# A change to a kernel

A Trainium2 kernel in Tile for eight cores. Each change is traced through the code before it is run; then its result is given, and at the end why.

## The inputs

From the reference program:

~~~python
kernel_name = 'mk_adj_resnorm_d2_adj_r2_6a0649'
~~~

The reference program's inputs, by name, type and shape, before any split over the cores:

~~~text
x: bfloat16 [2048, 256]
adj: bfloat16 [2048, 2048]
L1_gnn_W_sa: bfloat16 [256, 256]
L1_gnn_a_sa: bfloat16 [1, 512]
L1_gnn_W_gcnb: bfloat16 [256, 256]
L1_gnn_b_gcnb: bfloat16 [256]
L1_gnn_Wa: bfloat16 [1, 512]
L1_gnn_ba: bfloat16 [1]
L1_gnn_Wb: bfloat16 [1, 512]
L1_gnn_bb: bfloat16 [1]
~~~

## The kernel

This version passes the check below.

~~~python
from concourse import bass, mybir
from concourse.libnrt import PhysicalAddress, get_dma_mask_from_physical, logical_to_physical_core_id
F32 = mybir.dt.float32
BF16 = mybir.dt.bfloat16
ALU = mybir.AluOpType
ACT = mybir.ActivationFunctionType
ENG = mybir.EngineType
PSUM = bass.MemoryType.PSUM
GROUPS = [list(range(8))]
BIG = 1e30
D = 256
PIECES = ((0, 0, 64), (0, 64, 128), (1, 0, 64), (1, 64, 128))
def input_shard_spec():
    return {"adj": (("core_a", "core_b", "hbm"), None)}
def kernel(tc, ins, outs):
    nc = tc.nc
    x, adj = ins["x"], ins["adj"]
    W_sa, a_sa = ins["L1_gnn_W_sa"], ins["L1_gnn_a_sa"]
    W_g, b_g = ins["L1_gnn_W_gcnb"], ins["L1_gnn_b_gcnb"]
    Wa, ba, Wb, bb = ins["L1_gnn_Wa"], ins["L1_gnn_ba"], ins["L1_gnn_Wb"], ins["L1_gnn_bb"]
    out = outs[0]
    V, S, G, T = nc.vector, nc.scalar, nc.gpsimd, nc.tensor
    AX = mybir.AxisListType.X
    with tc.tile_pool(name="c", bufs=1) as cp, tc.tile_pool(name="w", bufs=2) as wp, tc.tile_pool(
        name="ps", bufs=1, space=PSUM
    ) as pp, tc.manual_schedule(engines={ENG.PE, ENG.DVE, ENG.Activation, ENG.SP, ENG.Pool}):
        a0c = [cp.tile([128, 512], BF16, name=f"a0c{c}") for c in range(4)]
        a1h = [cp.tile([128, 1024], BF16, name=f"a1h{c}") for c in range(2)]
        a_nat = [[a[:] for a in a0c], [a1h[c // 2][:, (c % 2) * 512 : (c % 2 + 1) * 512] for c in range(4)]]
        m_nat = [[cp.tile([128, 512], BF16, name=f"m_nat{t}{c}") for c in range(4)] for t in range(2)]
        x_sb = [cp.tile([128, 4, 257], BF16, name=f"x_sb{c}") for c in range(4)]
        x_loc = cp.tile([128, 2, D], BF16, name="x_loc")
        wsa = cp.tile([128, 2, D], BF16, name="wsa")
        wsaT = cp.tile([128, 2, D], BF16, name="wsaT")
        wg = cp.tile([128, 2, 258], BF16, name="wg")
        wr2 = cp.tile([128, 2, 2], BF16, name="wr2")
        bg_row = cp.tile([1, 258], BF16, name="bg_row")
        a_row = cp.tile([1, 512], BF16, name="a_row")
        a_rep = cp.tile([128, 4, 128], BF16, name="a_rep")
        ones_m = cp.tile([128, 128], BF16, name="ones_m")
        ident = cp.tile([128, 128], BF16, name="ident")
        eps = cp.tile([128, 2], F32, name="eps")
        NH = cp.tile([128, 1], F32, name="NH")
        warm = cp.tile([128, 512], BF16, name="warm")
        dummy = cp.tile([128, 1], F32, name="dummy")
        at = cp.tile([128, 16, 256], BF16, name="at")
        nt = cp.tile([128, 16, 256], BF16, name="nt")
        edge = cp.tile([128, 16, 256], BF16, name="edge")
        eraw = cp.tile([128, 4, 2, 256], BF16, name="eraw")
        sl_sb = cp.tile([128, 256], F32, name="sl_sb")
        et = cp.tile([128, 16, 256], BF16, name="et")
        x1p = [cp.tile([128, 258], BF16, name=f"x1p{t}") for t in range(2)]
        x1a = [cp.tile([128, 8, 130], BF16, name=f"x1a{t}") for t in range(2)]
        x1b = [cp.tile([128, 8, 128], BF16, name=f"x1b{t}") for t in range(2)]
        x1t = cp.tile([128, 2, 256], BF16, name="x1t")
        sr = [cp.tile([128, 8, 1], F32, name=f"sr{t}") for t in range(2)]
        msr = [cp.tile([128, 3, 8], F32, name=f"msr{t}") for t in range(2)]
        kmul = cp.tile([128, 3, 8], F32, name="kmul")
        th = cp.tile([128, 2, 2], F32, name="th")
        sg = cp.tile([128, 2, 2], F32, name="sg")
        isg = cp.tile([128, 2], F32, name="isg")
        den = cp.tile([128, 2], F32, name="den")
        ca = cp.tile([128, 2], F32, name="ca")
        wl_rep = cp.tile([128, 2, 128], BF16, name="wl_rep")
        pe = cp.tile([128, 2], F32, name="pe")
        uA = cp.tile([128, 2, 256], BF16, name="uA")
        hp = [cp.tile([128, 258], BF16, name=f"hp{t}") for t in range(2)]
        hg = [cp.tile([128, 8, 258], BF16, name=f"hg{t}") for t in range(2)]
        o_loc = [cp.tile([128, D], BF16, name=f"o_loc{t}") for t in range(2)]
        og = [cp.tile([128, 8, D], BF16, name=f"og{t}") for t in range(2)]
        V.memset(warm[:], 0.0)
        for c in range(4):
            V.memset(x_sb[c][:, :, 256:257], 1.0)
        V.memset(eps[:], 1e-5)
        V.memset(NH[:], -0.5)
        for i, v in enumerate((-1.0, 1.0 / 0.99, -0.01)):
            V.memset(kmul[:, i, :], v)
        for t in range(2):
            V.memset(hp[t][:, 256:258], 1.0)
        V.memset(og[1][:], 0.0)
        xv = x.rearrange("(c q p) d -> c p q d", p=128, q=4)
        def load_a0(eng, c):
            eng.dma_start(a_nat[0][c], adj[0:128, c * 512 : (c + 1) * 512])
        def load_a1(eng, c):
            eng.dma_start(a1h[c][:], adj[128:256, c * 1024 : (c + 1) * 1024])
        def load_x(eng, c):
            eng.dma_start(x_sb[c][:, :, 0:256], xv[c])
        load_a0(nc.sync, 0)
        load_a0(S, 2)
        load_a0(nc.sync, 1)
        load_a0(S, 3)
        S.activation(dummy[:], eps[:, 0:1], ACT.Sqrt)
        load_a1(nc.sync, 0)
        load_a1(nc.sync, 1)
        load_x(nc.sync, 0)
        load_x(nc.sync, 1)
        nc.sync.dma_start(wsa[:], W_sa.rearrange("(k p) d -> p k d", p=128))
        load_x(nc.sync, 2)
        load_x(nc.sync, 3)
        pid = nc.sync.partition_id()
        nc.sync.dma_start(x_loc[:], x[bass.ds(pid * 256, 256), :].rearrange("(t p) d -> p t d", t=2))
        G.dma_start(a_row[:], a_sa[:, :])
        G.memset(ident[:], 1.0)
        G.affine_select(
            out=ident[:], in_=ident[:], pattern=[[1, 128]], compare_op=ALU.is_equal, fill=0.0, base=0,
            channel_multiplier=-1,
        )
        G.memset(ones_m[:], 1.0)
        G.memset(og[0][:], 0.0)
        coll = tc.collective(
            replica_groups=GROUPS,
            shared_outs=[x1a[0][:], x1b[0][:], x1a[1][:], x1b[1][:], hg[0][:], hg[1][:], og[0][:], og[1][:]], sems=10,
        )
        cc = coll.__enter__()
        nc.sync.dma_start(wg[:, :, 0:256], W_g.rearrange("(k p) d -> p k d", p=128))
        with nc.allow_non_contiguous_dma(reason="tiny"):
            for n, W in ((0, Wa), (1, Wb)):
                wv = W.rearrange("o (h k p) -> (o p) h k", p=128, k=2)
                nc.sync.dma_start(wg[:, :, 256 + n], wv[:, 0, :])
                nc.sync.dma_start(wr2[:, :, n], wv[:, 1, :])
            nc.sync.dma_start(bg_row[:, 0:256], b_g.rearrange("(o n) -> o n", o=1))
            nc.sync.dma_start(bg_row[:, 256:257], ba.rearrange("(o n) -> o n", o=1))
            nc.sync.dma_start(bg_row[:, 257:258], bb.rearrange("(o n) -> o n", o=1))
        def bank(name, n, dt=F32):
            return pp.tile([128, 512], dt, name=name, tag=f"b{n}")
        def warmup(n, w):
            for _ in range(n):
                T.matmul(w, warm[:, 0:128], warm[:, 0 : w.shape[-1]], start=True, stop=True, skip_group_check=True)
        trs, trs_at = {}, {}
        def a_tr(t, g, n, eng=S):
            tr = bank(f"tr{t}{g}", n)
            trs[t, g] = tr
            for q in range(4):
                T.matmul(
                    tr[:, q * 128 : (q + 1) * 128], a_nat[t][g][:, q * 128 : (q + 1) * 128], ident[:],
                    start=(q == 0), stop=(q == 3), skip_group_check=True,
                )
            js, sl = slice(4 * g, 4 * g + 4), slice(t * 128, (t + 1) * 128)
            trs_at[t, g] = lambda e: (e.copy if e is S else e.tensor_copy)(
                at[:, js, sl], tr[:].rearrange("p (q i) -> p q i", q=4)
            )
            if eng is not None:
                trs_at[t, g](eng)
        def m_tr(t, g, eng):
            tr = trs[t, g]
            for q in range(4):
                T.matmul(
                    tr[:, q * 128 : (q + 1) * 128], m_nat[t][g][:, q * 128 : (q + 1) * 128], dg[t][:],
                    start=False, stop=(q == 3), skip_group_check=True,
                )
            js, sl = slice(4 * g, 4 * g + 4), slice(t * 128, (t + 1) * 128)
            src = tr[:].rearrange("p (q i) -> p q i", q=4)
            if eng is S:
                S.copy(nt[:, js, sl], src)
            else:
                V.tensor_copy(nt[:, js, sl], src)
        def mm1(t, g):
            for q in range(4):
                j = 4 * g + q
                T.matmul(
                    acc[t][:, 0:257], nt[:, j, t * 128 : (t + 1) * 128], x_sb[g][:, q, :],
                    start=(j == 0), stop=(j == 15),
                )
        cn = [cp.tile([128, 4], F32, name=f"cn{t}") for t in range(2)]
        dg = [cp.tile([128, 128], BF16, name=f"dg{t}") for t in range(2)]
        rr = [cp.tile([128, 1], F32, name=f"rr{t}") for t in range(2)]
        def count(t, c):
            V.tensor_scalar(
                out=m_nat[t][c][:], in0=a_nat[t][c], scalar1=0.0, scalar2=0.0, op0=ALU.is_gt, op1=ALU.add,
                accum_out=cn[t][:, c : c + 1],
            )
        def ratio(t):
            cj = wp.tile([128, 4], F32, name="cj")
            cm = wp.tile([128, 1], F32, name="cm")
            V.tensor_scalar(
                out=cj[:], in0=cn[t][:], scalar1=2.5e-25, scalar2=0.0, op0=ALU.max, op1=ALU.add, accum_out=cm[:]
            )
            G.tensor_tensor(out=rr[t][:], in0=cm[:], in1=NH[:], op=ALU.pow)
        def diag(t):
            V.tensor_scalar(out=dg[t][:], in0=ident[:], scalar1=rr[t][:], scalar2=None, op0=ALU.mult)
        def big(t, g, eng=V):
            js, sl = slice(4 * g, 4 * g + 4), slice(t * 128, (t + 1) * 128)
            if g >= 2:
                eng.tensor_scalar(
                    out=edge[:, js, sl], in0=at[:, js, sl], scalar1=0.0, scalar2=None, op0=ALU.not_equal
                )
            else:
                eng.tensor_scalar(
                    out=edge[:, js, sl], in0=at[:, js, sl], scalar1=0.0, scalar2=BIG, op0=ALU.is_equal, op1=ALU.mult
                )
        def ln1(t, fill=()):
            fill = list(fill)
            w = wp.tile([128, D], F32, name="w")
            deg = acc[t][:, 256:257]
            V.scalar_tensor_tensor(
                out=w[:], in0=x_loc[:, t, :], scalar=deg, in1=acc[t][:, 0:256], op0=ALU.mult, op1=ALU.add
            )
            e2 = wp.tile([128, 1], F32, name="e2")
            V.tensor_scalar(out=e2[:], in0=deg, scalar1=deg, scalar2=1e-5, op0=ALU.mult, op1=ALU.mult)
            st = wp.tile([128, 6], F32, name="st")
            mv = wp.tile([128, 2], F32, name="mv")
            V.bn_stats(out=st[:], in_=w[:])
            if fill:
                fill.pop(0)()
            V.bn_aggr(out=mv[:], in_=st[:])
            sd = wp.tile([128, 1], F32, name="sd")
            S.activation(sd[:], mv[:, 1:2], ACT.Sqrt, bias=e2[:])
            dot = wp.tile([128, 1], F32, name="dot")
            junk = wp.tile([128, D], F32, name="junk")
            V.scalar_tensor_tensor(
                out=junk[:], in0=w[:], scalar=mv[:, 0:1], in1=mi[:, 0:256], op0=ALU.subtract, op1=ALU.mult,
                accum_out=dot[:],
            )
            rs = wp.tile([128, 1], F32, name="rs")
            V.reciprocal(rs[:], sd[:])
            def high():
                V.tensor_scalar(out=x1p[t][:, 0:1], in0=dot[:], scalar1=rs[:], scalar2=None, op0=ALU.mult)
            if t == 0:
                high()
            V.tensor_scalar(
                out=x1p[t][:, 2:258], in0=w[:], scalar1=mv[:, 0:1], scalar2=rs[:], op0=ALU.subtract, op1=ALU.mult
            )
            if t == 1:
                high()
            V.scalar_tensor_tensor(
                out=x1p[t][:, 1:2], in0=dot[:], scalar=rs[:], in1=x1p[t][:, 0:1], op0=ALU.mult, op1=ALU.subtract
            )
        incs = {}
        def send(s, dst, src):
            incs[s] = incs.get(s, 0) + cc.remote_dma_broadcast_einops(
                dst, src, remote_sem=cc.sems[s], repeat="R p f -> S p R f"
            )
        def left_a(t):
            sl = slice(t * 128, (t + 1) * 128)
            tx = bank("tx", 5 if t == 0 else 4, BF16)
            for k in range(2):
                T.transpose(tx[:, k * 128 : (k + 1) * 128], x1p[t][:, 2 + k * 128 : 130 + k * 128], ident[:])
            (S.copy if t == 0 else V.tensor_copy)(x1t[:, :, sl], tx[:, 0:256].rearrange("p (k i) -> p k i", k=2))
        def left_b(t):
            for k in range(2):
                T.matmul(
                    sl_ps[:, t * 128 : (t + 1) * 128], wl_rep[:, k, :], x1t[:, k, t * 128 : (t + 1) * 128],
                    start=(k == 0), stop=(k == 1), skip_group_check=True,
                )
        def left_c(t):
            S.copy(sl_sb[:, t * 128 : (t + 1) * 128], sl_ps[:, t * 128 : (t + 1) * 128])
        wps = bank("wps", 0)
        warmup(4, wps[:])
        warmup(1, wps[:, 0:128])
        arp = bank("arp", 0)
        for g in (0, 2, 1, 3):
            a_tr(0, g, 1 + g)
            count(0, g)
        ratio(0)
        for b in range(4):
            T.matmul(
                arp[:, b * 128 : (b + 1) * 128], a_row[0:1, b * 128 : (b + 1) * 128], ones_m[0:1, :],
                start=(b == 0), stop=(b == 3), skip_group_check=True,
            )
        S.copy(a_rep[:], arp[:].rearrange("p (q i) -> p q i", q=4))
        count(1, 0)
        diag(0)
        big(0, 0, G)
        a_tr(1, 0, 6, eng=None)
        a_tr(1, 1, 5, eng=None)
        count(1, 1)
        count(1, 2)
        a_tr(1, 2, 7, eng=None)
        m_tr(0, 0, S)
        m_tr(0, 1, V)
        m_tr(0, 2, S)
        m_tr(0, 3, S)
        count(1, 3)
        ratio(1)
        big(0, 1, G)
        acc = [bank("acc0", 0), None]
        mm1(0, 0)
        a_tr(1, 3, 1, eng=None)
        wtp = bank("wtp", 2, BF16)
        for b in range(2):
            for k in range(2):
                T.transpose(
                    wtp[:, (2 * b + k) * 128 : (2 * b + k + 1) * 128], wsa[:, k, b * 128 : (b + 1) * 128], ident[:]
                )
        trs_at[1, 0](V)
        diag(1)
        trs_at[1, 1](V)
        S.copy(wsaT[:], wtp[:].rearrange("p (b d) -> p b d", b=2))
        trs_at[1, 2](S)
        trs_at[1, 3](S)
        big(1, 0, G)
        mm1(0, 1)
        mm1(0, 2)
        big(0, 2)
        m_tr(1, 0, V)
        mm1(0, 3)
        mi = bank("mi", 3)
        for b in range(2):
            T.matmul(mi[:, 0:256], a_rep[:, 2 + b, :], wsaT[:, b, :], start=(b == 0), stop=(b == 1))
        m_tr(1, 1, S)
        m_tr(1, 2, S)
        ln1(0)
        m_tr(1, 3, S)
        big(0, 3)
        acc[1] = bank("acc1", 6)
        mm1(1, 0)
        mm1(1, 1)
        mm1(1, 2)
        mm1(1, 3)
        send(0, x1a[0][:], x1p[0][:, 0:130])
        send(1, x1b[0][:], x1p[0][:, 130:258])
        def project(t):
            ph = bank("ph", 2)
            for k in range(2):
                T.matmul(
                    ph[:, 0:256], x1t[:, k, t * 128 : (t + 1) * 128], wsa[:, k, :], start=(k == 0), stop=(k == 1)
                )
            S.copy(hp[t][:, 0:256], ph[:, 0:256])
            send(3 * t + 2, hg[t][:], hp[t][:])
        left_a(0)
        wlp = bank("wlp", 4)
        for k in range(2):
            for b in range(2):
                T.matmul(
                    wlp[:, k * 128 : (k + 1) * 128], wsaT[:, b, k * 128 : (k + 1) * 128], a_rep[:, b, :],
                    start=(b == 0), stop=(b == 1),
                )
        S.copy(wl_rep[:], wlp[:, 0:256].rearrange("p (k d) -> p k d", k=2))
        project(0)
        sl_ps = bank("sl_ps", 5)
        left_b(0)
        fbs = [bank("fb0", 1), bank("fb1", 7)]
        for t in range(2):
            T.matmul(fbs[t][:, 0:258], ones_m[0:1, :], bg_row[:], start=True, stop=False, skip_group_check=True)
        UA = bank("UA", 0)
        def xs(t, r, k):
            return x1a[t][:, r, 2:130] if k == 0 else x1b[t][:, r, :]
        def mma(t, k):
            for r in range(8):
                T.matmul(
                    UA[:, k * 256 : (k + 1) * 256], xs(t, r, k), at[:, 2 * r + t, :],
                    start=(t == 0 and r == 0 and k == 0), stop=(t == 1 and r == 7), skip_group_check=True,
                )
        opened = set()
        def mme(t, h, rs, stop=False):
            for r in rs:
                T.matmul(
                    UE[h][:, 0:257], et[:, 2 * r + t, h * 128 : (h + 1) * 128], hg[t][:, r, 0:257],
                    start=h not in opened, stop=stop and r == rs[-1], skip_group_check=True,
                )
                opened.add(h)
        def escale(t):
            G.tensor_tensor(out=sr[t][:], in0=x1a[t][:, :, 0:1], in1=x1a[t][:, :, 1:2], op=ALU.add)
            G.tensor_tensor(
                out=msr[t][:], in0=kmul[:], in1=sr[t][:].rearrange("p r o -> p o r").to_broadcast([128, 3, 8]),
                op=ALU.mult,
            )
        def escore(t, r):
            j = 2 * r + t
            sc = wp.tile([128, 256], F32, name="sc", bufs=4)
            V.scalar_tensor_tensor(
                out=sc[:], in0=sl_sb[:], scalar=sr[t][:, r, :], in1=edge[:, j, :], op0=ALU.add, op1=ALU.max
            )
            S.activation(et[:, j, :], sc[:], ACT.Exp, bias=msr[t][:, 2, r : r + 1], scale=-0.99)
        def escore2(t, r):
            sc = wp.tile([128, 2, 256], F32, name="sc2", bufs=3)
            for q in range(2):
                V.tensor_scalar(
                    out=sc[:, q, :], in0=sl_sb[:], scalar1=msr[t][:, 0, r + q : r + q + 1], scalar2=msr[t][:, 1, r + q : r + q + 1],
                    op0=ALU.max, op1=ALU.add,
                )
            er = eraw[:, 2 * t + r // 2 - 2, :, :]
            S.activation(er, sc[:], ACT.Exp, scale=-0.99)
            js = slice(2 * r + t, 2 * r + t + 3, 2)
            G.tensor_tensor(out=et[:, js, :], in0=er, in1=edge[:, js, :], op=ALU.mult)
        for i, ap in ((0, x1a[0]), (1, x1b[0]), (2, hg[0])):
            cc.wait_inc(cc.sems[i], incs[i], acquire=[ap[:]])
        mma(0, 0)
        escale(0)
        ln1(1)
        left_c(0)
        S.activation(dummy[:], eps[:, 0:1], ACT.Exp)
        send(3, x1a[1][:], x1p[1][:, 0:130])
        send(4, x1b[1][:], x1p[1][:, 130:258])
        def mma_k1(rs):
            for r in rs:
                T.matmul(
                    UA[:, 256:512], xs(0, r, 1), at[:, 2 * r, :], start=False, stop=False, skip_group_check=True,
                )
        left_a(1)
        mma_k1(range(0, 3))
        big(1, 1)
        big(1, 2)
        big(1, 3)
        left_b(1)
        left_c(1)
        project(1)
        for i, ap in ((3, x1a[1]), (4, x1b[1]), (5, hg[1])):
            cc.wait_inc(cc.sems[i], incs[i], acquire=[ap[:]])
        escale(1)
        mma_k1(range(3, 8))
        escore(0, 0)
        slc = bank("slc", 3)
        for t in range(2):
            for k in range(2):
                T.matmul(
                    slc[:, t : t + 1], x1t[:, k, t * 128 : (t + 1) * 128], wl_rep[:, k, 0:1],
                    start=(t == 0 and k == 0), stop=(k == 1), skip_group_check=True,
                )
        for t in range(2):
            for k in range(2):
                T.matmul(
                    fbs[t][:, 256:258], x1t[:, k, t * 128 : (t + 1) * 128], wr2[:, k, :], start=False, stop=False,
                    skip_group_check=True,
                )
        mma(1, 0)
        mma(1, 1)
        UE = [bank("UE0", 6), bank("UE1", 4)]
        escore2(0, 4)
        escore2(0, 6)
        escore(0, 1)
        S.activation(pe[:], slc[:, 0:2], ACT.Exp, scale=0.01)
        escore2(1, 4)
        escore2(1, 6)
        escore(0, 2)
        S.copy(uA[:], UA[:].rearrange("p (k i) -> p k i", k=2))
        escore(0, 3)
        mme(0, 0, (0, 4, 5, 1))
        mme(0, 1, (0, 4, 5, 1))
        mme(0, 0, (6, 7))
        for t in range(2):
            sl = slice(t * 128, (t + 1) * 128)
            for k in range(2):
                T.matmul(
                    fbs[t][:, 0:258], uA[:, k, sl], wg[:, k, :], start=False, stop=(k == 1), skip_group_check=True
                )
        mme(0, 0, (2, 3))
        mme(0, 1, (6, 7, 2, 3))
        escore(1, 0)
        for t in range(2):
            S.activation(th[:, t, :], fbs[t][:, 256:258], ACT.Tanh, scale=0.5)
        escore(1, 1)
        escore(1, 2)
        escore(1, 3)
        V.tensor_scalar(out=pe[:], in0=pe[:], scalar1=1e-5, scalar2=None, op0=ALU.mult)
        V.tensor_scalar(out=sg[:], in0=th[:], scalar1=0.5, scalar2=0.5, op0=ALU.mult, op1=ALU.add)
        t1s = []
        for t in range(2):
            t1 = wp.tile([128, D], F32, name="t1")
            V.tensor_scalar(
                out=t1[:], in0=fbs[t][:, 0:256], scalar1=sg[:, t, 1:2], scalar2=0.5, op0=ALU.mult, op1=ALU.mult
            )
            t1s.append(t1)
        V.tensor_scalar(out=isg[:], in0=sg[:, :, 0], scalar1=1e-15, scalar2=0.5, op0=ALU.max, op1=ALU.mult)
        V.reciprocal(isg[:], isg[:])
        mme(1, 0, (4, 5))
        mme(1, 1, (4, 5))
        mme(1, 0, (6, 7, 0, 1, 2, 3), stop=True)
        mme(1, 1, (6, 7, 0, 1, 2, 3), stop=True)
        y2s, mvs, rss = [None, None], [None, None], [None, None]
        def weight(t):
            V.scalar_tensor_tensor(
                out=den[:, t : t + 1], in0=UE[t][:, 256:257], scalar=pe[:, t : t + 1], in1=isg[:, t : t + 1],
                op0=ALU.add, op1=ALU.mult,
            )
        def mix(t):
            t2 = wp.tile([128, D], F32, name="t2")
            V.scalar_tensor_tensor(
                out=t2[:], in0=t1s[t][:], scalar=den[:, t : t + 1], in1=UE[t][:, 0:256], op0=ALU.mult, op1=ALU.add
            )
            y2s[t] = t2
        def gate(t):
            V.reciprocal(ca[:, t : t + 1], den[:, t : t + 1])
            t3 = wp.tile([128, D], F32, name="t3")
            S.activation(t3[:], y2s[t][:], ACT.Tanh, scale=ca[:, t : t + 1])
            y2s[t] = t3
        def residual(t):
            y2 = wp.tile([128, D], F32, name="y2")
            V.scalar_tensor_tensor(
                out=y2[:], in0=y2s[t][:], scalar=0.5, in1=x1p[t][:, 2:258], op0=ALU.mult, op1=ALU.add
            )
            y2s[t] = y2
        def moments(t):
            st = wp.tile([128, 6], F32, name="st2")
            mvs[t] = wp.tile([128, 2], F32, name="mv2")
            V.bn_stats(out=st[:], in_=y2s[t][:])
            if t == 1:
                finish(0)
            V.bn_aggr(out=mvs[t][:], in_=st[:])
            rss[t] = wp.tile([128, 1], F32, name="rs2")
            if t == 0:
                v = wp.tile([128, 1], F32, name="v2")
                V.tensor_scalar(out=v[:], in0=mvs[t][:, 1:2], scalar1=1e-5, scalar2=None, op0=ALU.add)
                G.tensor_tensor(out=rss[t][:], in0=v[:], in1=NH[:], op=ALU.pow)
            else:
                sd = wp.tile([128, 1], F32, name="sd2")
                S.activation(sd[:], mvs[t][:, 1:2], ACT.Sqrt, bias=eps[:, 0:1])
                def late():
                    V.reciprocal(rss[t][:], sd[:])
                return late
        def finish(t):
            V.tensor_scalar(
                out=o_loc[t][:], in0=y2s[t][:], scalar1=mvs[t][:, 0:1], scalar2=rss[t][:], op0=ALU.subtract,
                op1=ALU.mult,
            )
        weight(0)
        mix(0)
        weight(1)
        gate(0)
        mix(1)
        gate(1)
        S.activation(dummy[:], eps[:, 0:1], ACT.Sqrt)
        residual(0)
        moments(0)
        residual(1)
        moments(1)()
        finish(1)
        for arm in tc.SwitchCoreId([ENG.Pool]):
            me = arm.logical % 8
            dst = logical_to_physical_core_id(arm.logical - me, arm.node_id_4, trn_type="TRN2")
            pa = PhysicalAddress.from_phys(dst, node_id=arm.node_id_4)
            mask = get_dma_mask_from_physical(arm.pa.phys % 128, dst)
            for i, (t, lo, hi) in enumerate(PIECES):
                cc.remote_dma(
                    og[t][lo:hi, me, :], o_loc[t][lo:hi, :], remote_sem=cc.sems[6 + i], pid=pa.pnc,
                    routing_id=pa.rid, dma_engine_mask=mask,
                )
            if me == 0:
                total = 0
                for r in range(8):
                    src = logical_to_physical_core_id(arm.logical - me + r, arm.node_id_4, trn_type="TRN2")
                    total += bin(get_dma_mask_from_physical(src, dst)).count("1")
                for i, (t, lo, hi) in enumerate(PIECES):
                    cc.wait_inc(cc.sems[6 + i], total, acquire=[og[t][lo:hi]])
        coll.__exit__(None, None, None)
        ov = out.rearrange("(r t p) d -> t p r d", p=128, t=2)
        for t, lo, hi in PIECES:
            nc.sync.dma_start(ov[t][lo:hi], og[t][lo:hi])
~~~

## The check

Each version is built for the chip and then run in the instruction-level simulator with its race detector on. The run must end, and the outputs must be finite and agree with the reference within bounds. A version can fail by a data race, a semaphore race, a deadlock, NaN or inf, wrong values, a read of memory that it has not written, or a refusal by the build. The simulator fills memory that was never written with NaN and refuses most reads of bytes that still belong to an earlier tile. Tile gives a tile its slot at its first write; tiles of one tag take their slots in the order in which the code first writes them, while other ready work may be reordered; a deadlock over slots is found when the kernel is built.

## Change 1, to the kernel above

~~~diff
--- before.py
+++ after.py
@@ -1,3 +1,4 @@
+import math
 from concourse import bass, mybir
 from concourse.libnrt import PhysicalAddress, get_dma_mask_from_physical, logical_to_physical_core_id
 F32 = mybir.dt.float32
@@ -7,7 +8,6 @@
 ENG = mybir.EngineType
 PSUM = bass.MemoryType.PSUM
 GROUPS = [list(range(8))]
-BIG = 1e30
 D = 256
 PIECES = ((0, 0, 64), (0, 64, 128), (1, 0, 64), (1, 64, 128))
 def input_shard_spec():
@@ -46,7 +46,7 @@
         at = cp.tile([128, 16, 256], BF16, name="at")
         nt = cp.tile([128, 16, 256], BF16, name="nt")
         edge = cp.tile([128, 16, 256], BF16, name="edge")
-        eraw = cp.tile([128, 4, 2, 256], BF16, name="eraw")
+        eraw = cp.tile([128, 16, 256], BF16, name="eraw")
         sl_sb = cp.tile([128, 256], F32, name="sl_sb")
         et = cp.tile([128, 16, 256], BF16, name="et")
         x1p = [cp.tile([128, 258], BF16, name=f"x1p{t}") for t in range(2)]
@@ -64,6 +64,9 @@
         wl_rep = cp.tile([128, 2, 128], BF16, name="wl_rep")
         pe = cp.tile([128, 2], F32, name="pe")
         uA = cp.tile([128, 2, 256], BF16, name="uA")
+        e001 = cp.tile([128, 1], F32, name="e001")
+        srl = cp.tile([128, 2], F32, name="srl")
+        dj = cp.tile([128, 2], F32, name="dj")
         hp = [cp.tile([128, 258], BF16, name=f"hp{t}") for t in range(2)]
         hg = [cp.tile([128, 8, 258], BF16, name=f"hg{t}") for t in range(2)]
         o_loc = [cp.tile([128, D], BF16, name=f"o_loc{t}") for t in range(2)]
@@ -73,10 +76,9 @@
             V.memset(x_sb[c][:, :, 256:257], 1.0)
         V.memset(eps[:], 1e-5)
         V.memset(NH[:], -0.5)
-        for i, v in enumerate((-1.0, 1.0 / 0.99, -0.01)):
+        for i, v in enumerate((-1.0, 1.0, -0.99)):
             V.memset(kmul[:, i, :], v)
-        for t in range(2):
-            V.memset(hp[t][:, 256:258], 1.0)
+        V.memset(e001[:], math.exp(-0.01))
         V.memset(og[1][:], 0.0)
         xv = x.rearrange("(c q p) d -> c p q d", p=128, q=4)
         def load_a0(eng, c):
@@ -180,13 +182,14 @@
             V.tensor_scalar(out=dg[t][:], in0=ident[:], scalar1=rr[t][:], scalar2=None, op0=ALU.mult)
         def big(t, g, eng=V):
             js, sl = slice(4 * g, 4 * g + 4), slice(t * 128, (t + 1) * 128)
-            if g >= 2:
+            if eng is V:
                 eng.tensor_scalar(
                     out=edge[:, js, sl], in0=at[:, js, sl], scalar1=0.0, scalar2=None, op0=ALU.not_equal
                 )
             else:
                 eng.tensor_scalar(
-                    out=edge[:, js, sl], in0=at[:, js, sl], scalar1=0.0, scalar2=BIG, op0=ALU.is_equal, op1=ALU.mult
+                    out=edge[:, js, sl], in0=at[:, js, sl], scalar1=0.0, scalar2=0.0, op0=ALU.is_equal,
+                    op1=ALU.is_equal,
                 )
         def ln1(t, fill=()):
             fill = list(fill)
@@ -309,13 +312,18 @@
         mm1(1, 3)
         send(0, x1a[0][:], x1p[0][:, 0:130])
         send(1, x1b[0][:], x1p[0][:, 130:258])
+        def decay(t):
+            G.tensor_tensor(out=srl[:, t : t + 1], in0=x1p[t][:, 0:1], in1=x1p[t][:, 1:2], op=ALU.add)
+            G.tensor_tensor(out=dj[:, t : t + 1], in0=e001[:], in1=srl[:, t : t + 1], op=ALU.pow)
+            G.tensor_copy(hp[t][:, 256:257], dj[:, t : t + 1])
+        decay(0)
         def project(t):
             ph = bank("ph", 2)
             for k in range(2):
                 T.matmul(
                     ph[:, 0:256], x1t[:, k, t * 128 : (t + 1) * 128], wsa[:, k, :], start=(k == 0), stop=(k == 1)
                 )
-            S.copy(hp[t][:, 0:256], ph[:, 0:256])
+            S.activation(hp[t][:, 0:256], ph[:, 0:256], ACT.Copy, scale=dj[:, t : t + 1])
             send(3 * t + 2, hg[t][:], hp[t][:])
         left_a(0)
         wlp = bank("wlp", 4)
@@ -355,29 +363,30 @@
                 out=msr[t][:], in0=kmul[:], in1=sr[t][:].rearrange("p r o -> p o r").to_broadcast([128, 3, 8]),
                 op=ALU.mult,
             )
-        def escore(t, r):
+        def eexp(t, r):
             j = 2 * r + t
-            sc = wp.tile([128, 256], F32, name="sc", bufs=4)
-            V.scalar_tensor_tensor(
-                out=sc[:], in0=sl_sb[:], scalar=sr[t][:, r, :], in1=edge[:, j, :], op0=ALU.add, op1=ALU.max
-            )
-            S.activation(et[:, j, :], sc[:], ACT.Exp, bias=msr[t][:, 2, r : r + 1], scale=-0.99)
-        def escore2(t, r):
-            sc = wp.tile([128, 2, 256], F32, name="sc2", bufs=3)
+            S.activation(eraw[:, j, :], sl_sb[:], ACT.Exp, bias=msr[t][:, 2, r : r + 1], scale=-0.99)
+        def emin(t, r, n=1):
+            js = slice(2 * r + t, 2 * (r + n - 1) + t + 1, 2)
+            V.tensor_tensor(out=et[:, js, :], in0=eraw[:, js, :], in1=edge[:, js, :], op=ALU.min)
+        scs = {}
+        def esum(t, r):
+            sc = scs[t, r] = wp.tile([128, 2, 256], F32, name="sc2", bufs=3)
             for q in range(2):
                 V.tensor_scalar(
-                    out=sc[:, q, :], in0=sl_sb[:], scalar1=msr[t][:, 0, r + q : r + q + 1], scalar2=msr[t][:, 1, r + q : r + q + 1],
-                    op0=ALU.max, op1=ALU.add,
-                )
-            er = eraw[:, 2 * t + r // 2 - 2, :, :]
-            S.activation(er, sc[:], ACT.Exp, scale=-0.99)
+                    out=sc[:, q, :], in0=sl_sb[:], scalar1=msr[t][:, 0, r + q : r + q + 1],
+                    scalar2=msr[t][:, 1, r + q : r + q + 1], op0=ALU.max, op1=ALU.add,
+                )
+        def emul(t, r):
             js = slice(2 * r + t, 2 * r + t + 3, 2)
-            G.tensor_tensor(out=et[:, js, :], in0=er, in1=edge[:, js, :], op=ALU.mult)
+            S.activation(eraw[:, js, :], scs[t, r][:], ACT.Exp, scale=-0.99)
+            G.tensor_tensor(out=et[:, js, :], in0=eraw[:, js, :], in1=edge[:, js, :], op=ALU.mult)
         for i, ap in ((0, x1a[0]), (1, x1b[0]), (2, hg[0])):
             cc.wait_inc(cc.sems[i], incs[i], acquire=[ap[:]])
         mma(0, 0)
         escale(0)
         ln1(1)
+        decay(1)
         left_c(0)
         S.activation(dummy[:], eps[:, 0:1], ACT.Exp)
         send(3, x1a[1][:], x1p[1][:, 0:130])
@@ -399,7 +408,6 @@
             cc.wait_inc(cc.sems[i], incs[i], acquire=[ap[:]])
         escale(1)
         mma_k1(range(3, 8))
-        escore(0, 0)
         slc = bank("slc", 3)
         for t in range(2):
             for k in range(2):
@@ -416,32 +424,40 @@
         mma(1, 0)
         mma(1, 1)
         UE = [bank("UE0", 6), bank("UE1", 4)]
-        escore2(0, 4)
-        escore2(0, 6)
-        escore(0, 1)
+        eexp(0, 0)
+        esum(0, 4)
+        emin(0, 0)
+        emul(0, 4)
+        esum(0, 6)
+        eexp(0, 1)
+        emul(0, 6)
+        emin(0, 1)
+        esum(1, 4)
         S.activation(pe[:], slc[:, 0:2], ACT.Exp, scale=0.01)
-        escore2(1, 4)
-        escore2(1, 6)
-        escore(0, 2)
-        S.copy(uA[:], UA[:].rearrange("p (k i) -> p k i", k=2))
-        escore(0, 3)
-        mme(0, 0, (0, 4, 5, 1))
-        mme(0, 1, (0, 4, 5, 1))
-        mme(0, 0, (6, 7))
+        eexp(0, 2)
+        emul(1, 4)
+        esum(1, 6)
+        emin(0, 2)
+        V.tensor_copy(uA[:], UA[:].rearrange("p (k i) -> p k i", k=2))
+        eexp(0, 3)
+        emul(1, 6)
+        emin(0, 3)
+        for r in range(4):
+            eexp(1, r)
+            if r % 2:
+                emin(1, r - 1, 2)
+        first = (0, 4, 5, 1, 2, 6, 7, 3)
+        mme(0, 0, first)
+        mme(0, 1, first[:4])
         for t in range(2):
             sl = slice(t * 128, (t + 1) * 128)
             for k in range(2):
                 T.matmul(
                     fbs[t][:, 0:258], uA[:, k, sl], wg[:, k, :], start=False, stop=(k == 1), skip_group_check=True
                 )
-        mme(0, 0, (2, 3))
-        mme(0, 1, (6, 7, 2, 3))
-        escore(1, 0)
+        mme(0, 1, first[4:])
         for t in range(2):
             S.activation(th[:, t, :], fbs[t][:, 256:258], ACT.Tanh, scale=0.5)
-        escore(1, 1)
-        escore(1, 2)
-        escore(1, 3)
         V.tensor_scalar(out=pe[:], in0=pe[:], scalar1=1e-5, scalar2=None, op0=ALU.mult)
         V.tensor_scalar(out=sg[:], in0=th[:], scalar1=0.5, scalar2=0.5, op0=ALU.mult, op1=ALU.add)
         t1s = []
@@ -453,10 +469,9 @@
             t1s.append(t1)
         V.tensor_scalar(out=isg[:], in0=sg[:, :, 0], scalar1=1e-15, scalar2=0.5, op0=ALU.max, op1=ALU.mult)
         V.reciprocal(isg[:], isg[:])
-        mme(1, 0, (4, 5))
-        mme(1, 1, (4, 5))
-        mme(1, 0, (6, 7, 0, 1, 2, 3), stop=True)
-        mme(1, 1, (6, 7, 0, 1, 2, 3), stop=True)
+        second = (4, 5, 0, 1, 6, 7, 2, 3)
+        mme(1, 0, second, stop=True)
+        mme(1, 1, second, stop=True)
         y2s, mvs, rss = [None, None], [None, None], [None, None]
         def weight(t):
             V.scalar_tensor_tensor(
~~~

### Trace

1. The hunks in order.
 - `import math` is added and `BIG` goes.
 - `eraw` becomes `[128,16,256]`. `e001`, `srl` and `dj` are new.
 - `kmul` becomes (-1, 1, -0.99). The memset of `hp[t][:, 256:258]` goes, and `e001` is set to exp(-0.01).
 - `big` writes 1/0 on both engines.
 - `decay(t)` is new and writes `srl`, `dj` and `hp[t][:, 256:257]`. `project` scales its copy by `dj`.
 - `escore` and `escore2` become `eexp`, `emin`, `esum` and `emul`. Tag `sc` goes; `sc2` keeps 3 buffers.
 - `decay(1)` follows `ln1(1)`.
 - The score section is reordered, `uA` is copied by V, and the `mme` lists are regrouped.

2. Does the algebra survive? The old weight on an edge was exp(-0.99·relu(s) - 0.01·sr), with s = sl + sr. `decay` forms `srl` = high + low part, then `e001` to that power, which is exp(-0.01·sr) for the source row. `hp` columns 0:256 are multiplied by it and column 256 holds it. So the factor moves from `et` into `hg`, in the numerator and in the denominator column alike. `pe` still carries exp(0.01·sl)·1e-5, so `weight` stays consistent.

3. Does `et` hold exp(-0.99·relu(s)) with the mask? For r < 4, `eexp` gives exp(-0.99·sl + msr[2]), where msr[2] = -0.99·sr, so exp(-0.99·s). `emin` takes the minimum with an edge of 1 or 0: min(exp(-0.99·s), 1) on an edge, 0 off it. For r ≥ 4, `esum` gives max(sl, -sr) + sr = relu(s), and `emul` applies Exp at -0.99 and multiplies by the edge. Both are right.

4. Is every edge now 1/0? The V branch uses `not_equal`. The G branch does is_equal 0, then is_equal 0 on the result: at = 0 gives 1, then 0; at ≠ 0 gives 0, then 1. Calls (0,0), (0,1) and (1,0) go to G and the other five to V, so all eight blocks agree. No use of `BIG` is left.

5. Indices. `emin(0,0)` uses slice(0,1,2): row 0. `emin(1,0,2)` uses slice(1,4,2): rows 1 and 3. `emin(1,2,2)` uses slice(5,8,2): rows 5 and 7. `emul(0,4)` uses slice(8,11,2): rows 8 and 10. `emul(1,6)` uses slice(13,16,2): rows 13 and 15. `eexp` fills rows 0 to 7 and `emul` rows 8 to 15, so `eraw` and `et` are covered. `sc2` is [128,2,256], matching two rows.

6. Slots of `sc2`: four tiles, three buffers. The fourth, `esum(1, 6)`, needs the tile of (0,4), freed by the Exp in `emul(0, 4)`. That Exp stands earlier on ScalarE, behind only `eexp(0, 0)`, whose inputs `sl_sb` and `msr` are done. V then has `emin(0, 2)`, the `uA` copy and `emin(0, 3)`. The copy waits on `mma(1, 1)`, which stands on TensorE before any `mme`. No cycle closes.

7. TensorE order: `mme(0, 0, first)` needs `et` row 6 from `emin(0, 3)`, which depends on no later matmul. `first` and `second` are permutations of 0..7. `opened` gives start to the first matmul of each UE tile, and stop falls on r = 3. `mme(0, 1, first[4:])` continues an open group in bank 4 while `fbs` uses banks 1 and 7. No bank is shared.

8. Could GpSimd order block the exchange? `decay(0)` stands before the waits on semaphores 0 to 2 and needs only `x1p[0]` and `e001`. `project(0)` needs `dj` and then sends on semaphore 2, so every core sends before it must receive. `decay(1)` precedes `project(1)`, which precedes the waits on 3 to 5. Semaphore counts do not change.

9. Operands: `pow` on GpSimd has SBUF fp32 inputs, as `ratio` has. The Copy with a `[128,1]` scale reads PSUM and writes bf16 SBUF. The Trainium skill's ScalarE page allows scale as a per-partition pointer. The V copy of `UA` takes one PSUM input. All are legal on the printed evidence.

10. Who writes all bytes of `hp[t]`? The tile is `[128, 258]`. `project` writes 0:256 and `G.tensor_copy(hp[t][:, 256:257], dj[:, t : t + 1])` writes column 256. The deleted `V.memset(hp[t][:, 256:258], 1.0)` was the only writer of column 257. No line of the new version writes it.

11. Is column 257 read? `send(3 * t + 2, hg[t][:], hp[t][:])` passes the full 258 columns, so the transfer reads 2 bytes per partition that nobody wrote, on every core, for t = 0 first. The receivers hold that fill in `hg[t][:, r, 257]`. `mme` reads `hg[t][:, r, 0:257]`, so the fill stays out of the matmuls and the output. The read itself remains, and the check lists a read of unwritten memory as a fault.

12. Does the pool or an earlier tile supply those bytes? `cp` has one buffer per name and `hp0`/`hp1` have no predecessor, so they hold the NaN fill. The siblings are complete: `x1p` has 0, 1 and 2:258 written, and `og` is memset.

13. Space: `eraw` grows 4096 bytes per partition, `sc` frees four 1024-byte slots, and the small tiles add little. No problem arises.

14. Weighing: values, slots, order and banks close. The one fault is column 257 of `hp`, read by the first `project` send on every schedule. It never reaches arithmetic, so a pass remains possible if the copy of the fill goes unnoticed. The forecast is a failure by reading memory never written.

Verdict before the run: it reads memory that it has not written, or goes out of bounds (chance of passing: 36 in 100).

### Result

The version read memory that it had not written, or went out of bounds.

~~~text
concourse.bass_interp.WorkerFailure: Worker process crashed during simulation: 1 (exit code 1), 8 (exit code 1)
Worker 1 raised RuntimeError: Attempt to read data for sbuf tensor hp0_166 (id: 67) accessed memory that's partially uninitialized
(The other workers' errors are in this exception's `raised`, and on stderr.)
~~~

## Trying a fix

Steps 10 to 12 of the trace found this fault: `hp0_166` is `hp[0]`, whose column 257 lost its only writer with the deleted memset, and `send(3 * t + 2, hg[t][:], hp[t][:])` still reads all 258 columns. The repair tried here writes that column for both `t`; column 256 already belongs to `decay`.

~~~diff
--- before.py
+++ after.py
@@ -80,4 +80,6 @@
             V.memset(kmul[:, i, :], v)
         V.memset(e001[:], math.exp(-0.01))
+        for t in range(2):
+            V.memset(hp[t][:, 257:258], 1.0)
         V.memset(og[1][:], 0.0)
         xv = x.rearrange("(c q p) d -> c p q d", p=128, q=4)
~~~

Columns 0:256, 256 and 257 of `hp[0]` and `hp[1]` then each have a writer before the send, and `mme` still stops at column 256. The memset touches only early, disjoint bytes and adds no space and no semaphore count. What stays open is a second fault behind the first: the values from `pow` and the bf16 decay factor, the order of the new score section, or the bounds, none of which the failed run reached. Chance of passing: 85 in 100.

The patched version passed the check.

The run confirms that column 257 was the only fault the check met; the patched version was not run on a chip. The patch cures it and gives up nothing of the change. Ending the send and its destination at column 257 is another place to mend, untested. The forecast's "none of which the failed run reached" is too wide: `project(0)` reads `dj` from the `pow` of `decay(0)` before that send, so that `pow` had run, its values uncompared.

## Why change 1 failed

The rule comes from the check: a version can fail by a read of memory that it has not written, even when the value is never used. Before the change, `V.memset(hp[t][:, 256:258], 1.0)` covered the padding column along with column 256, for both tiles.

On a chip the code shows no harm: the stray column arrives as `hg[t][:, r, 257]`, while `mme` takes `hg[t][:, r, 0:257]`, so it enters no matmul. Only the checker objects; a chip run is not run.

The trace in hindsight. Steps 10 and 11 decided it, and they hold. Step 14 left open that the check might let the fill pass unnoticed; the result settles that it does not. Steps 2 to 9 closed the algebra, slots and order; the patched version keeps all those lines and passes, which supports them in the simulator.

To carry over. When a change deletes an initialising memset and replaces it with narrower writes, add up the columns still written and compare them with the columns that each later read of the tile takes, a send included, even where the padding column is never used in arithmetic.
